# A change to a kernel

A Trainium2 kernel in Tile for eight cores. Each change is traced through the code before it is run; then its result is given, and at the end why.

## The inputs

From the reference program:

~~~python
kernel_name = 'mk_macaron_d1_jaxref_r4_16e6c2'
_drawn_inputs = setup_float32
def setup_float32(seed: int=0):
    np.random.seed(seed)
    _w = jnp.asarray
    def _L0_attn_setup():
        import jax, jax.numpy as jnp
        import numpy as np
        B, T, C = (4, 1024, 256)
        H = 16
        LS = 64
        EPS = 1e-06
        def rmsnorm(x, w):
            xf = x.astype(jnp.float32)
            y = xf * jax.lax.rsqrt(jnp.mean(xf * xf, axis=-1, keepdims=True) + EPS)
            return y.astype(x.dtype) * w
        key = jax.random.key(0)
        k1, k2, k3 = jax.random.split(key, 3)
        x = jax.random.normal(k1, (B, T, C), dtype=jnp.float32)
        w_qkv = jax.random.normal(k2, (C, 3 * C), dtype=jnp.float32) * (1.0 / np.sqrt(C))
        ln_w = jnp.ones((C,), dtype=jnp.float32)
        w_proj = jax.random.normal(k3, (C, C), dtype=jnp.float32) * (1.0 / np.sqrt(C))
        return {'x': x, 'w_qkv': w_qkv, 'ln_w': ln_w, 'w_proj': w_proj}
    _L0_attn_in = _L0_attn_setup()
    def _L0_ffn_setup():
        import jax, jax.numpy as jnp
        import numpy as np
        B, S, H = (4, 512, 256)
        E, K = (8, 2)
        I_R, I_S = (4 * H, 8 * H)
        CAP_FACTOR = 1.25
        SCALE = 1.0
        key = jax.random.key(0)
        ks = jax.random.split(key, 9)
        std = 0.02
        return {'x': jax.random.normal(ks[0], (B, S, H), jnp.float32), 'router_w': std * jax.random.normal(ks[1], (E, H), jnp.float32), 'rg': std * jax.random.normal(ks[2], (E, H, I_R), jnp.float32), 'ru': std * jax.random.normal(ks[3], (E, H, I_R), jnp.float32), 'rd': std * jax.random.normal(ks[4], (E, I_R, H), jnp.float32), 'sg': std * jax.random.normal(ks[5], (H, I_S), jnp.float32), 'su': std * jax.random.normal(ks[6], (H, I_S), jnp.float32), 'sd': std * jax.random.normal(ks[7], (I_S, H), jnp.float32)}
    _L0_ffn_in = _L0_ffn_setup()
    _d = {'L0_attn_x': _L0_attn_in['x'], 'L0_attn_w_qkv': _L0_attn_in['w_qkv'], 'L0_attn_ln_w': _L0_attn_in['ln_w'], 'L0_attn_w_proj': _L0_attn_in['w_proj'], 'L0_ffn_router_w': _L0_ffn_in['router_w'], 'L0_ffn_rg': _L0_ffn_in['rg'], 'L0_ffn_ru': _L0_ffn_in['ru'], 'L0_ffn_rd': _L0_ffn_in['rd'], 'L0_ffn_sg': _L0_ffn_in['sg'], 'L0_ffn_su': _L0_ffn_in['su'], 'L0_ffn_sd': _L0_ffn_in['sd']}
    _x0 = _d['L0_attn_x']
    _d['L0_attn_x'] = jax.random.normal(jax.random.fold_in(jax.random.key(0), 1), (2, 2048, 256), dtype=_x0.dtype)
    del _x0
    return _d
def setup_float32(seed=0):
    import zlib
    import numpy as np
    out = dict(_drawn_inputs(seed))
    spreads = {'L0_attn_ln_w': (1.0, 0.2)}
    factors = {'L0_ffn_router_w': 3.758, 'L0_ffn_rg': 3.293, 'L0_ffn_ru': 3.254, 'L0_ffn_rd': 3.248}
    for name, (base, spread) in spreads.items():
        noise = np.random.default_rng([zlib.crc32(name.encode()), seed]).standard_normal(out[name].shape)
        drawn = base * np.exp(spread * noise) if base else spread * noise
        out[name] = jnp.asarray(drawn.astype(out[name].dtype))
    for name, factor in factors.items():
        out[name] = (out[name] * factor).astype(out[name].dtype)
    return out
def setup_inputs():
    return {k: jnp.asarray(v).astype(jnp.bfloat16) for k, v in setup_float32(0).items()}
~~~

## The kernel

This version passes the check below. Parts that the changes do not touch are left out, as marked.

~~~python
from contextlib import nullcontext
import numpy as np
import ml_dtypes
import concourse.bass as bass
from concourse import mybir
from concourse.replica_groups import get_cc_xor_peer_info
F32 = mybir.dt.float32
BF = mybir.dt.bfloat16
FH = mybir.dt.float16
I32 = mybir.dt.int32
U32 = mybir.dt.uint32
ALU = mybir.AluOpType
ACTF = mybir.ActivationFunctionType
AX = mybir.AxisListType.X
GROUPS = [list(range(8))]
CORE = ("core_a", "core_b", "hbm")
EPS_LN = 1e-5
EPS_ATT = 1e-6
EPS_MOE = float(np.finfo(np.float32).eps)
NEG = -1e30
def input_shard_spec():
    return {
        "L0_attn_x": ("core_a", ("core_b", "hbm"), None),
        "L0_ffn_rg": (CORE, None, None),
        "L0_ffn_ru": (CORE, None, None),
        "L0_ffn_rd": (CORE, None, None),
    }
def _constants():
# ... lines 29 to 37 left out
    before = np.zeros((128, 15, 4, 8), np.float32)
# ... lines 39 to 47 left out
    causal = np.tile(causal1, (1, 8))
# ... lines 49 to 57 left out
    ca = np.concatenate([causal, basel.reshape(128, 1024), np.tile(caust, (1, 4))], axis=1).astype(
# ... lines 59 to 67 left out
    ebase = np.tile(640.0 * e8, 4)
# ... lines 69 to 80 left out
def kernel(tc, ins, outs):
# ... lines 82 to 95 left out
    ):
        with tc.high_priority():
            pid = nc.gpsimd.partition_id()
        xb = pp.tile([128, 4, 256], BF, name="xb")
# ... lines 100 to 102 left out
        cb = cp.tile([128, cb_np.shape[1]], BF, name="cb")
        nc.scalar.dma_start(out=cb[:], in_=cb_d[:, :])
        scr = cp.tile([128, 1], F32, name="scr")
        zeros = cp.tile([128, 512], BF, name="zeros")
        nc.vector.memset(zeros[:], 0.0)
        table = nc.scalar.activation(scr[:], zeros[:, 0:1], ACTF.Silu)
        cf = cp.tile([128, cf_np.shape[1]], F32, name="cf")
        ch = cp.tile([128, ch_np.shape[1]], FH, name="ch")
        lnw = cp.tile([128, 2], BF, name="lnw")
# ... lines 112 to 130 left out
        rw = cp.tile([8, 256], BF, name="rw")
        nc.sync.dma_start(out=rw[:], in_=ins["L0_ffn_router_w"][:, :])
        w_sg = wp.tile([128, 2, 2048], BF, name="w_sg")
        w_su = wp.tile([128, 2, 2048], BF, name="w_su")
        w_sd = wp.tile([128, 16, 256], BF, name="w_sd")
        w_rg = wp.tile([128, 2, 1024], BF, name="w_rg")
        w_ru = wp.tile([128, 2, 1024], BF, name="w_ru")
        w_rd = wp.tile([128, 8, 256], BF, name="w_rd")
        w_qkv = wp.tile([128, 2, 768], BF, name="w_qkv")
        w_pr = wp.tile([128, 2, 256], BF, name="w_pr")
        ca = cp.tile([128, ca_np.shape[1]], BF, name="ca")
# ... lines 142 to 150 left out
        def hold(w, src):
            nc.gpsimd.tensor_copy(w[(slice(0, 1), 0, slice(0, 1))], src)
        def load_routed(src):
            for w, n in ((w_rg, "rg"), (w_ru, "ru"), (w_rd, "rd")):
                hold(w, src)
                nc.sync.dma_start(out=w[:], in_=ins["L0_ffn_" + n][0].rearrange("(k p) i -> p k i", p=128))
        def load_rest(src):
            hold(w_sd, src)
            nc.sync.dma_start(out=w_sd[:], in_=ins["L0_ffn_sd"].rearrange("(k p) i -> p k i", p=128))
            hold(w_qkv, src)
            nc.sync.dma_start(out=w_qkv[:], in_=ins["L0_attn_w_qkv"].rearrange("(k p) i -> p k i", p=128))
            hold(w_pr, src)
            nc.sync.dma_start(out=w_pr[:], in_=ins["L0_attn_w_proj"].rearrange("(k p) i -> p k i", p=128))
            nc.gpsimd.tensor_copy(ca[0:1, 0:1], src)
            nc.sync.dma_start(out=ca[:], in_=ca_d[:, :])
        def warm(n):
            wps = ps.tile([128, 512], F32, name="wps", tag="gu", bufs=6)
            for _ in range(n):
                nc.tensor.matmul(wps[:], zeros[:, 0:128], zeros[:], start=True, stop=True)
        rwT = cp.tile([128, 2, 8], BF, name="rwT")
        rsum = cp.tile([128, 8], F32, name="rsum")
        osel = cp.tile([32, 4], BF, name="osel")
        before = cp.tile([32, 8, 32], BF, name="before")
        def router_setup():
            tp = ps.tile([128, 2, 8], BF, name="tp", tag="tp")
            for k in range(2):
                nc.tensor.transpose(tp[:, k, :], rw[:, k * 128 : (k + 1) * 128], ident[0:8, 0:8])
            nc.vector.tensor_copy(rwT[:], tp[:])
        def router_sums():
            rsp = ps.tile([128, 8], F32, name="rsp", tag="tp")
            for k in range(2):
                nc.tensor.matmul(rsp[:], ones, rwT[:, k, :], start=k == 0, stop=k == 1)
            nc.vector.tensor_copy(rsum[:], rsp[:])
        def core_setup():
            with tc.issue_after(pows[-1].ins):
                nc.gpsimd.tensor_copy(osel[:], oselc[:, bass.ds(pid * 4, 4)])
                nc.gpsimd.tensor_copy(
                    before[:].rearrange("p c x -> p (c x)"), beforec[:, bass.ds((7 - pid) * 32, 256)]
                )
        iotaw = cp.tile([128, 128, 8], FH, name="iotaw")
        hmask = cp.tile([128, 2, 8, 64], FH, name="hmask")
        lnq = cp.tile([128, 2], F32, name="lnq")
        vbd = pp.tile([128, 4, 2, 8, 2, 17], FH, name="vbd")
        every = pp.tile([128, 4, 8, 256], BF, name="every")
        def list_setup():
            nc.vector.tensor_copy(iotaw[:], iota0.unsqueeze(2).broadcast_to((128, 128, 8)))
        def late_setup():
            with tc.issue_after(pows[-1].ins):
                nc.gpsimd.memset(vbd[:], 0.0)
                nc.gpsimd.memset(vbd[0:64, :, :, :, 0, 16:17], 1.0)
                nc.gpsimd.memset(vbd[64:128, :, :, :, 1, 16:17], 1.0)
            nc.vector.tensor_tensor(lnq[:], lnw[:], lnw[:], ALU.mult)
            nc.vector.tensor_scalar(lnq[:], lnq[:], 0.25, None, ALU.mult)
            for k in range(2):
                nc.vector.tensor_scalar(
                    hmask[:, k].rearrange("p h c -> p (h c)"), hmaskc, lnq[:, k : k + 1], None, ALU.mult
                )
# ... lines 208 to 214 left out
        def powm(out_ap, in_ap, n):
            with tc.high_priority():
                pows.append(nc.gpsimd.tensor_tensor(out_ap, in_ap, mhalf[:, 0:n], ALU.pow))
        def ln_stats(xt, mv, tiles):
            for t in tiles:
                st = wk.tile([128, 6], F32, name="st", tag="st", bufs=4)
                nc.vector.bn_stats(st[:], xt[:, t, :])
                nc.vector.bn_aggr(mv[:, t, :], st[:])
        def ln_rstd(mv, rstd, t0, n):
            ve = wk.tile([128, n], F32, name="ve", tag="ve%d" % n, bufs=4)
            nc.vector.tensor_scalar(ve[:], mv[:, t0 : t0 + n, 1], EPS_LN, None, ALU.add)
            powm(rstd[:, t0 : t0 + n], ve[:], n)
        def ln_apply(xt, xln, mv, rstd, t, eng):
            return eng.tensor_scalar(
                xln, xt[:, t, :], mv[:, t, 0:1], rstd[:, t : t + 1], ALU.subtract, ALU.mult
            )
        def transposed(xln, xlnT, t):
            tp = ps.tile([128, 2, 128], FH, name="tp", tag="tp")
            for k in range(2):
                nc.tensor.transpose(tp[:, k, :], xln[:, t, k * 128 : (k + 1) * 128], identh)
            nc.scalar.copy(xlnT[:, :, t * 128 : (t + 1) * 128], tp[:])
        def glu(w_g, w_u, k_it, rhsT, n, hT):
            for it in range(k_it):
                s = slice(it * 128, (it + 1) * 128)
                gu = ps.tile([128, 2, 256], F32, name="gu", tag="gu", bufs=6)
                for w, o in ((w_g, gu[:, 0, :n]), (w_u, gu[:, 1, :n])):
                    for k in range(2):
                        nc.tensor.matmul(o, w[:, k, s], rhsT[:, k, :n], start=k == 0, stop=k == 1)
                a = wk.tile([128, 512], F32, name="a", tag="silu", bufs=5)
                nc.scalar.activation(a[:, :n], gu[:, 0, :n], ACTF.Silu)
                last = nc.vector.tensor_tensor(hT[:, it, :n], gu[:, 1, :n], a[:, :n], ALU.mult)
            return last
        def ffn(layer, xt, xln, xlnT, mv, rstd, xraw=None, front=None):
            L = str(layer)
            rows = nc.dram_tensor("rows" + L, (128, 8, 1024), FH)
            eo = nc.dram_tensor("eo" + L, (8, 128, 1280), BF)
            b48 = (128, 4, 8)
            b248 = (128, 2, 4, 8)
            lg = wk.tile([128, 4, 8], F32, name="lg")
            mx = pp.tile([128, 4, 8], F32, name="mx", tag="mx")
            is01 = pp.tile([128, 2, 4, 8], F32, name="is01", tag="is01")
            selT = pp.tile([32, 128], BF, name="selT", tag="selT")
            selA = pp.tile([32, 8, 128], BF, name="selA", tag="selA")
            hS = pp.tile([128, 16, 512], BF, name="hS", tag="hS")
            xg = pp.tile([128, 5, 256], FH, name="xg", tag="xg")
            idx = wk.tile([128, 2, 4], I32, name="idx")
            wv = wk.tile([128, 2, 4], F32, name="wv")
            d = {}
            def router_logits():
                lp = ps.tile([128, 4, 8], F32, name="lp", tag="tp")
                for t in range(4):
                    ts = slice(t * 128, (t + 1) * 128)
                    for k in range(2):
                        src = xlnT if xraw is None else xraw
                        nc.tensor.matmul(lp[:, t, :], src[:, k, ts], rwT[:, k, :], start=k == 0, stop=k == 1)
                d["lp"] = lp
            def router_offset():
                mw = wk.tile([128, 4, 8], F32, name="mw")
                nc.vector.tensor_tensor(
                    mw[:], mv[:, :, 0:1].broadcast_to(b48), rsum[:].unsqueeze(1).broadcast_to(b48), ALU.mult
                )
                d["mw"] = mw
            def router_top2():
# ... lines 278 to 281 left out
                mi = wk.tile([128, 4, 8], U32, name="mi")
# ... lines 283 to 292 left out
                sel = wk.tile([128, 4, 8], BF, name="sel")
                d["sel"] = sel
                nc.vector.tensor_tensor(sel[:], is01[:, 0], is01[:, 1], ALU.add)
            def selection_transposed():
                sel = d["sel"]
                sT = ps.tile([32, 128], F32, name="sT", tag="tp")
                nc.tensor.matmul(sT[:], sel[:].rearrange("p t e -> p (t e)"), ident, start=True, stop=True)
                nc.vector.tensor_copy(selT[:], sT[:])
# ... lines 301 to 317 left out
            def own_column():
                op = ps.tile([128, 8, 4], F32, name="op", tag="tp")
                for c in range(8):
                    nc.tensor.matmul(op[:, c, :], selA[:, c, :], osel[:], start=True, stop=True)
                own = wk.tile([128, 32], BF, name="own")
                nc.vector.tensor_copy(own[:], op[:].rearrange("p c t -> p (c t)"))
                d["own"] = own
            def own_places():
                own = d["own"]
                pp2 = ps.tile([128, 2, 32], F32, name="pp2", tag="tp")
                nc.tensor.matmul(pp2[:, 0, :], ones, own[:], start=True, stop=True)
                nc.tensor.matmul(pp2[:, 1, :], tri2, own[:], start=True, stop=True)
                scn = wk.tile([128, 32], F32, name="scn")
                nc.vector.tensor_tensor_scan(scn[:], scanm, pp2[:, 0, :], 0.0, ALU.mult, ALU.add)
                val = wk.tile([128, 32], I32, name="val")
                nc.vector.scalar_tensor_tensor(val[:], scn[:], 4095.0, pp2[:, 1, :], ALU.add, ALU.add)
                lo_i = wk.tile([128, 32], I32, name="lo_i")
                nc.vector.tensor_scalar(lo_i[:], val[:], 127, None, ALU.bitwise_and)
                hi = wk.tile([128, 32], I32, name="hi")
                nc.vector.tensor_scalar(hi[:], val[:], 7, None, ALU.arith_shift_right)
                lo = wk.tile([128, 32], FH, name="lo")
                nc.vector.tensor_copy(lo[:], lo_i[:])
                hoh = wk.tile([128, 5, 32], FH, name="hoh")
# ... lines 341 to 347 left out
                rh = wk.tile([128, 5, 32], FH, name="rh")
                nc.vector.tensor_tensor(rh[:], hoh[:], rowid.unsqueeze(1).broadcast_to(b532), ALU.mult)
                d["lo"], d["rh"] = lo, rh
                d["lp2"] = ps.tile([128, 5], F32, name="lp2", tag="tp")
            def one_hot(jb):
                oh = wk.tile([128, 128, 8], FH, name="oh", tag="oh", bufs=4)
                nc.vector.tensor_tensor(
                    oh[:],
                    iotaw[:],
                    d["lo"][:, jb * 8 : jb * 8 + 8].unsqueeze(1).broadcast_to((128, 128, 8)),
                    ALU.is_equal,
                )
                d["oh", jb] = oh
            def place(jb):
                for j in range(8 * jb, 8 * jb + 8):
                    nc.tensor.matmul(
                        d["lp2"][:], d["oh", jb][:, :, j % 8], d["rh"][:, :, j], start=j == 0, stop=j == 31
                    )
            def fetch():
                lst = wk.tile([128, 5], I32, name="lst")
# ... lines 368 to 379 left out
            def pe(it, c0=0, n=512, eng=None):
                s = slice(it * 128, (it + 1) * 128)
                if n == 256:
                    gu = ps.tile([128, 2, 256], F32, name="gu", tag="gu", bufs=6)
                    g, u = gu[:, 0, :], gu[:, 1, :]
                else:
                    g = ps.tile([128, 512], F32, name="g", tag="gu", bufs=6)[:]
                    u = ps.tile([128, 512], F32, name="u", tag="gu", bufs=6)[:]
                for w, o in ((w_sg, g), (w_su, u)):
                    for k in range(2):
                        nc.tensor.matmul(o, w[:, k, s], xlnT[:, k, c0 : c0 + n], start=k == 0, stop=k == 1)
                a = wk.tile([128, 512], F32, name="a", tag="silu", bufs=5)
                silus.append(nc.scalar.activation(a[:, :n], g, ACTF.Silu))
                if eng is not None:
                    us = wk.tile([128, 256], F32, name="us", tag="us", bufs=3)
# ... lines 395 to 398 left out
            def mul(it, c0=0, n=512):
                if (it, c0) not in ua:
                    return
                u, a = ua.pop((it, c0))
                nc.vector.scalar_tensor_tensor(hS[:, it, c0 : c0 + n], u, 0.5, a[:, :n], ALU.mult, ALU.mult)
            def token_scale():
                ms = wk.tile([128, 4], F32, name="ms")
                nc.vector.tensor_tensor(ms[:], rstd[:], rstd[:], ALU.mult)
                nc.vector.tensor_tensor(ms[:], ms[:], mv[:, :, 1], ALU.mult)
                nc.vector.tensor_scalar(ms[:], ms[:], EPS_MOE, None, ALU.add)
                r2 = wk.tile([128, 4], F32, name="r2")
                powm(r2[:], ms[:], 4)
                d["r2"] = r2
            def combine_weights():
                r2 = d["r2"]
                if xraw is not None:
                    nc.vector.tensor_tensor(r2[:], r2[:], rstd[:], ALU.mult)
                dd = wk.tile([128, 4], F32, name="dd")
                nc.vector.tensor_tensor(dd[:], mx[:, :, 0], mx[:, :, 1], ALU.subtract)
                nc.vector.tensor_tensor(dd[:], dd[:], r2[:], ALU.mult)
                th = wk.tile([128, 4], F32, name="th")
                nc.scalar.activation(th[:], dd[:], ACTF.Tanh, scale=0.5)
                hw = wk.tile([128, 2, 4], F32, name="hw")
                d["th"], d["hw"] = th, hw
            def carry():
                cap = ps.tile([32, 128], F32, name="cap", tag="tp")
                for c in range(8):
                    nc.tensor.matmul(cap[:], before[:, c, :], selA[:, c, :], start=c == 0, stop=c == 7)
                d["cap"] = cap
            def token_places():
                th, hw = d["th"], d["hw"]
                nc.vector.tensor_scalar(hw[:, 0], th[:], 0.25, 0.25, ALU.mult, ALU.add)
                nc.vector.tensor_scalar(hw[:, 1], th[:], -0.25, 0.25, ALU.mult, ALU.add)
                car = wk.tile([32, 1], F32, name="car")
                nc.vector.tensor_reduce(car[:], d["cap"][:], AX, ALU.add)
                posT = wk.tile([32, 128], F32, name="posT")
                nc.vector.tensor_tensor_scan(posT[:], onesf[0:32, :], selT[:], car[:], ALU.mult, ALU.add)
                posh = wk.tile([32, 128], FH, name="posh")
                nc.vector.tensor_scalar(posh[:], posT[:], -1.0, 1000.0, ALU.add, ALU.min)
                d["posh"] = posh
            def token_index():
                pt2 = ps.tile([128, 32], FH, name="pt2", tag="tp")
                nc.tensor.transpose(pt2[:], d["posh"][:], identh[0:32, 0:32])
                po = wk.tile([128, 32], I32, name="po")
                nc.vector.tensor_copy(po[:], pt2[:])
                hio = wk.tile([128, 32], I32, name="hio")
                nc.vector.tensor_scalar(hio[:], po[:], 7, None, ALU.arith_shift_right)
                va = wk.tile([128, 4, 8], F32, name="va")
                nc.vector.tensor_scalar(va[:].rearrange("p t e -> p (t e)"), po[:], 640.0, None, ALU.is_lt)
                r1 = wk.tile([128, 32], F32, name="r1")
                nc.vector.scalar_tensor_tensor(r1[:], hio[:], -639.0, ebase, ALU.mult, ALU.add)
                va2 = wk.tile([128, 2, 4, 8], F32, name="va2")
                nc.vector.tensor_tensor(va2[:], is01[:], va[:].unsqueeze(1).broadcast_to(b248), ALU.mult)
                ro = wk.tile([128, 4, 8], F32, name="ro")
# ... lines 453 to 455 left out
                vs = wk.tile([128, 2, 4], F32, name="vs")
                nc.vector.tensor_reduce(vs[:], va2[:], AX, ALU.add)
                rr = wk.tile([128, 2, 4, 8], F32, name="rr")
                nc.vector.tensor_tensor(rr[:], va2[:], ro[:].unsqueeze(1).broadcast_to(b248), ALU.mult)
                nc.vector.tensor_tensor(wv[:], d["hw"][:], vs[:], ALU.mult)
                idxf = wk.tile([128, 2, 4], F32, name="idxf")
# ... lines 462 to 466 left out
            def ahead(n, lag=3, eng=None):
                for _ in range(n):
                    pe(*half[done[0]], eng=eng)
                    done[0] += 1
                    behind(lag)
            def behind(lag):
                while done[1] < done[0] - lag:
                    mul(*half[done[1]])
                    done[1] += 1
# ... lines 476 to 561 left out
            def down(t, ks=range(16)):
                if ks[0] == 0:
                    acc[t] = ps.tile([128, 256], F32, name="dp", tag="gu", bufs=6)
# ... lines 565 to 574 left out
            def own_tokens():
                token_places()
                token_index()
                for t in range(4):
                    for i in range(2):
                        nc.gpsimd.tensor_scalar(wdiag[:, t, i, :], identh, wv[:, i, t : t + 1], None, ALU.mult)
            wdiag = pp.tile([128, 4, 2, 128], FH, name="wdiag", tag="wdiag")
            eos = pp.tile([128, 5, 256], BF, name="eos", tag="eos")
# ... lines 583 to 586 left out
            ) as cc:
                for ch_, (i0, ni) in enumerate(chunks):
                    n = ni * 128
                    xgT = wk.tile([128, 2, 256], FH, name="xgT", tag="xgT")
                    tp = ps.tile([128, 2, 256], FH, name="tp", tag="tp")
# ... lines 592 to 599 left out
                    hR = wk.tile([128, 8, 256], BF, name="hR", tag="hR")
                    last = glu(w_rg, w_ru, 8, xgT, n, hR)
                    for i in range(ni):
                        ep = ps.tile([128, 256], F32, name="ep", tag="gu", bufs=6)
# ... lines 604 to 621 left out
            def gather(t, only=None, yg=None):
                if yg is None:
                    yg = wk.tile([128, 2, 256], BF, name="yg", tag="yg", bufs=4)
                for i in range(2) if only is None else (only,):
                    gather_one(yg, i, t)
                return yg
            def gather_one(yg, i, t):
                nc.gpsimd.indirect_dma_start(
                    out=yg[:, i, :],
                    out_offset=None,
                    in_=eo_v,
                    in_offset=bass.IndirectOffsetOnAxis(ap=idx[:, i, t : t + 1], axis=0),
                )
            def combine(t, yg):
                for i in range(2):
                    nc.tensor.matmul(acc[t][:], wdiag[:, t, i, :], yg[:, i, :], start=False, stop=i == 1)
                return acc[t]
            def rest(n):
                ahead(min(n, total - done[0]), 1)
                behind(0)
            yield gather, combine, down, rest
        def tile_steps(t, h, xt, xnew, xlnT2):
# ... lines 644 to 656 left out
            xl = wk.tile([128, 1, 256], FH, name="xl", bufs=4)
            st = wk.tile([128, 6], F32, name="st", tag="st", bufs=4)
            ve = wk.tile([128, 1], F32, name="ve", tag="ve1", bufs=4)
# ... lines 660 to 675 left out
            tp = ps.tile([128, 2, 128], FH, name="tp", tag="tp")
# ... lines 677 to 679 left out
            xT = wk.tile([128, 2, 256], FH, name="xT", bufs=4)
# ... lines 681 to 686 left out
            qk = ps.tile([128, 512], F32, name="qk", tag="gu", bufs=6)
# ... lines 688 to 690 left out
            ssq = wk.tile([128, 2], F32, name="ssq", bufs=4)
            sqj = wk.tile([128, 256], BF, name="sqj", bufs=4)
# ... lines 693 to 697 left out
            rqk = wk.tile([128, 2], F32, name="rqk", bufs=4)
            nc.vector.tensor_scalar(ssq[:], ssq[:], 1.0 / 256, EPS_ATT, ALU.mult, ALU.add)
            yield "rqk", "G", 664, (("ssq",),), None, ()
            powm(rqk[:], ssq[:], 2)
            qn = wk.tile([128, 256], FH, name="qn", bufs=3)
            kn = wk.tile([128, 256], FH, name="kn", bufs=3)
            yield "qn", "D", 392, (("rqk",),), None, ()
            nc.vector.tensor_scalar(qn[:], qk[:, 0:256], rqk[:, 0:1], None, ALU.mult)
            yield "kn", "A", 358, (("qn",),), None, ("qk%d" % t,)
            nc.scalar.activation(kn[:], qk[:, 256:512], ACTF.Copy, scale=rqk[:, 1:2])
            yield "tq", "P", 264, (("kn",), ("qn",)), ("tp", "tq%d" % t), ()
            tq = ps.tile([128, 4, 128], FH, name="tq", tag="tp")
            for i in range(4):
                nc.tensor.transpose(
                    tq[:, i, :], (qn, kn)[i // 2][:, i % 2 * 128 : i % 2 * 128 + 128], identh
                )
            yield "qT", "A", 478, (("tq",),), None, ("tq%d" % t,)
            qkT = wk.tile([128, 4, 128], FH, name="qkT", bufs=4)
            nc.scalar.copy(qkT[:], tq[:])
            kbd = wk.tile([128, 2, 2, 8, 64], FH, name="kbd", bufs=3)
            nm = wk.tile([128, 16], F32, name="nm", bufs=4)
            S, ST = {}, {}
            h.update(kbd=kbd, qkT=qkT, ST=ST)
            for k in range(2):
                yield "kb%d" % k, "D", 602, (("qT",),), None, ()
                shape = (128, 2, 8, 64)
                nc.vector.tensor_tensor(
                    kbd[:, k],
                    qkT[:, 2 + k, :].rearrange("p (g c) -> p g c", g=2).unsqueeze(2).broadcast_to(shape),
                    hmask[:, k].unsqueeze(1).broadcast_to(shape),
                    ALU.mult,
                )
                yield "S%d" % k, "P", 635, (("kb%d" % k,),), ("gu", "S%d%d" % (k, t)), ()
                S[k] = ps.tile([128, 512], F32, name="S", tag="gu", bufs=6)
                nc.tensor.matmul(S[k][:], ident, causal, start=True, stop=False, skip_group_check=True)
                for g in range(2):
                    nc.tensor.matmul(
                        S[k][64 * g : 64 * g + 64, :],
                        qkT[:, k, 64 * g : 64 * g + 64],
                        kbd[:, k, g].rearrange("p h c -> p (h c)"),
                        start=False,
                        stop=True,
                        skip_group_check=True,
                    )
            for k in range(2):
                yield "nm%d" % k, "D", 598, (("S%d" % k,),), None, ("S%d%d" % (k, t),)
                nc.vector.tensor_reduce(
                    nm[:, 8 * k : 8 * k + 8], S[k][:].rearrange("p (h c) -> p h c", c=64), AX, ALU.max, negate=True
                )
            nmb = wk.tile([128, 2, 16], BF, name="nmb", bufs=4)
            yield "nb", "D", 290, (("nm1",), ("nm0",)), None, ()
            nc.vector.tensor_copy(nmb[:, 0, :], nm[:])
            nc.vector.tensor_tensor(nmb[:, 1, :], nm[:], nmb[:, 0, :], ALU.subtract)
            yield "nt", "P", 66, (("nb",),), ("tp", "nt%d" % t), ()
            nt = ps.tile([128, 128], F32, name="nt", tag="tp")
            nc.tensor.matmul(nt[64:96, :], nmb[:].rearrange("p a h -> p (a h)"), ident, start=True, stop=True)
            yield "ca", "A", 158, (("nt",),), None, ("nt%d" % t,)
            nc.scalar.copy(baser[64:96, t, :], nt[64:96, :])
            PT = wk.tile([128, 8, 128], FH, name="PT", bufs=3)
            for k in range(2):
                yield "U%d" % k, "P", 264, (("ca",), ("T%d" % k,)), None, ()
                for a in range(4):
                    nc.tensor.matmul(
                        ST[k][:, a, :], basel[:, 4 * k + a, :], baser[0:96, t, :], start=False, stop=True,
                        skip_group_check=True,
                    )
                yield "e%d" % k, "A", 478, (("U%d" % k,),), None, ("T%d%d" % (k, t),)
                nc.scalar.activation(PT[:, 4 * k : 4 * k + 4, :], ST[k][:], ACTF.Exp)
            yield "yp", "P", 357, (("e0",), ("e1",), ("vb",)), ("gu", "yp%d" % t), ()
            yp = ps.tile([128, 8, 34], F32, name="yp", tag="gu", bufs=6)
            for a in range(8):
                for g in range(2):
                    nc.tensor.matmul(
                        yp[64 * g : 64 * g + 64, a, :],
                        PT[:, a, 64 * g : 64 * g + 64],
                        vbd[:, t, g, a].rearrange("p h d -> p (h d)"),
                        start=True,
                        stop=True,
                    )
            ypv = yp[:].rearrange("p a (h d) -> p (a h) d", h=2)
            rec = wk.tile([128, 16], F32, name="rec", bufs=4)
            yield "rec", "D", 165, (("yp",),), None, ()
            nc.vector.reciprocal(rec[:], ypv[:, :, 16])
            y = wk.tile([128, 16, 16], FH, name="y", bufs=4)
            yield "y", "D", 335, (("rec",),), None, ("yp%d" % t,)
            nc.vector.tensor_tensor(
                y[:], ypv[:, :, 0:16], rec[:].unsqueeze(2).broadcast_to((128, 16, 16)), ALU.mult
            )
            yield "ty", "P", 132, (("y",),), ("tp", "ty%d" % t), ()
            ty = ps.tile([128, 2, 128], FH, name="ty", tag="tp")
            yf = y[:].rearrange("p h d -> p (h d)")
            for k in range(2):
                nc.tensor.transpose(ty[:, k, :], yf[:, k * 128 : (k + 1) * 128], identh)
            yield "yT", "A", 264, (("ty",),), None, ("ty%d" % t,)
            yT = wk.tile([128, 2, 128], FH, name="yT", bufs=4)
            nc.scalar.copy(yT[:], ty[:])
            if t == 3:
                yield "tab", "A", 1380, (("yT",),), None, ()
                nc.scalar.activation(scr[:], yT[:, 0, 0:1], ACTF.Silu)
            yield "op", "P", 262, (("yT",),), ("gu", "op%d" % t), ()
            op = ps.tile([128, 256], F32, name="op", tag="gu", bufs=6)
            for k in range(2):
                nc.tensor.matmul(op[:], yT[:, k, :], w_pr[:, k, :], start=k == 0, stop=k == 1)
            yield "x2", "D", 335, (("op",), ("x1",)), None, ("op%d" % t,)
            nc.vector.tensor_tensor(xnew[:, t, :], op[:], xt[:, t, :], ALU.add)
            st2 = wk.tile([128, 6], F32, name="st", tag="st", bufs=4)
            ve2 = wk.tile([128, 1], F32, name="ve", tag="ve1", bufs=4)
            yield "st2", "D", 331, (("x2",),), None, ()
            nc.vector.bn_stats(st2[:], xnew[:, t, :])
            yield "mv2", "D", 75, (("st2",),), None, ()
            nc.vector.bn_aggr(mvf[:, t, :], st2[:])
            yield "ve2", "D", 70, (("mv2",),), None, ()
            nc.vector.tensor_scalar(ve2[:], mvf[:, t : t + 1, 1], EPS_LN, None, ALU.add)
            yield "rs2", "G", 505, (("ve2",),), None, ()
            powm(rsf[:, t : t + 1], ve2[:], 1)
            yield "xm", "D", 323, (("rs2",),), None, ()
            ln_apply(xnew, xln[1][:, t, :], mvf, rsf, t, nc.vector)
            yield "tm", "P", 132, (("xm",),), ("tp", "tm%d" % t), ()
            tp2 = ps.tile([128, 2, 128], FH, name="tp", tag="tp")
            for k in range(2):
                nc.tensor.transpose(tp2[:, k, :], xln[1][:, t, k * 128 : (k + 1) * 128], identh)
            yield "xm2", "A", 264, (("tm",),), None, ("tm%d" % t,)
            nc.scalar.copy(xlnT2[:, :, t * 128 : (t + 1) * 128], tp2[:])
        def tile_copy(t, h, xt):
            yield "x1", "A", 264, (("xl",),), None, ("acc%d" % t,)
            nc.scalar.copy(xt[:, t, :], h["xp"][:])
        def tile_values(t, h):
            yield "vp", "P", 524, (("xT",),), ("gu", "vp%d" % t), ()
            vp = ps.tile([128, 2, 256], F32, name="vp", tag="gu", bufs=6)
            for g in range(2):
                for k in range(2):
                    nc.tensor.matmul(
                        vp[:, g, :],
                        h["xT"][:, k, g * 128 : (g + 1) * 128],
                        w_qkv[:, k, 512:768],
                        start=k == 0,
                        stop=k == 1,
                    )
            yield "vb", "A", 528, (("vp",),), None, ("vp%d" % t,)
            vv = vp[:].rearrange("p g (a h d) -> p (g a) h d", h=2, d=16)
            for hp in range(2):
                r = slice(64 * hp, 64 * hp + 64)
                nc.scalar.copy(
                    vbd[r, t, :, :, hp, 0:16].rearrange("p g a d -> p (g a) d"), vv[r, :, hp, :]
                )
        def tile_scores(t, h):
            for k in range(2):
                yield "T%d" % k, "P", 373, (("kb%d" % k,),), ("gu", "T%d%d" % (k, t)), ()
                ST = ps.tile([128, 4, 128], F32, name="ST", tag="gu", bufs=6)
                h["ST"][k] = ST
                for a in range(4):
                    for g in range(2):
                        nc.tensor.matmul(
                            ST[:, a, 64 * g : 64 * g + 64],
                            h["kbd"][:, k, g, 2 * a : 2 * a + 2, :].rearrange("p h c -> p (h c)"),
                            h["qkT"][:, k, 64 * g : 64 * g + 64],
                            start=a == 0 and g == 0,
                            stop=False,
                            skip_group_check=True,
                        )
        def interleave(streams, free, done, live):
            late = {"PA": 197, "PD": 193, "DP": 165, "DD": 60, "DG": 155, "GD": 70, "AP": 179, "AD": 141,
                    "AA": 60, "GA": 100, "DA": 128, "PP": 30, "GP": 100}
            room = {"gu": 6, "tp": 2}
            freed = {"gu": [0] * (room["gu"] - len(live)), "tp": [0, 0]}
            kind = {key: "gu" for key in live}
            heads = {}
            seen = 0
            for i, (gen, wait, _) in enumerate(streams):
                heads[i] = next(gen, None)
            while any(h is not None for h in heads.values()):
                best = None
                for i, h in heads.items():
                    if h is None:
                        continue
                    name, eng, ns, needs, takes, frees = h
                    start = free[eng]
                    for need in needs:
                        key = (streams[i][2], need[0])
                        if key not in done:
                            key = need[0]
                        if key not in done:
                            start = None
                            break
                        end, by = done[key]
                        start = max(start, end + (need[1] if len(need) > 1 else late.get(by + eng, 150)))
                    if start is None:
                        continue
                    if takes is not None:
                        if not freed[takes[0]]:
                            continue
                        start = max(start, min(freed[takes[0]]) + 150)
                    rank = (start + streams[i][1], i)
                    if best is None or rank < best[0]:
                        best = (rank, i, start)
                _, i, start = best
                name, eng, ns, needs, takes, frees = heads[i]
                if takes is not None:
                    freed[takes[0]].remove(min(freed[takes[0]]))
                    kind[takes[1]] = takes[0]
                free[eng] = start + ns
                i_ns = streams[i][2]
                done[(i_ns, name)] = (start + ns, eng)
                if (i_ns, name) in ((3, "tab"), (1, "xm2")):
                    seen += 1
                    if seen == 2:
                        done["*z"] = (start + ns, eng)
                if name[0] == "*":
                    done[name[1:]] = (start + ns, eng)
                for key in frees:
                    freed[kind[key]].append(start + ns)
                heads[i] = next(streams[i][0], None)
        x1 = pp.tile([128, 4, 256], F32, name="x1")
        x2 = pp.tile([128, 4, 256], F32, name="x2")
        x3 = pp.tile([128, 4, 256], BF, name="x3")
        xln = [pp.tile([128, 4, 256], FH, name="xln%d" % i) for i in range(2)]
        xlnT = [pp.tile([128, 2, 512], FH, name="xlnT%d" % i) for i in range(2)]
        mv = [pp.tile([128, 4, 2], F32, name="mv%d" % i) for i in range(3)]
        rstd = [pp.tile([128, 4], F32, name="rstd%d" % i) for i in range(3)]
        xraw = pp.tile([128, 2, 512], BF, name="xraw")
        def raw_transposed(t0, t1):
            for t in range(t0, t1):
                tp = ps.tile([128, 2, 128], BF, name="tp", tag="tp")
                for k in range(2):
                    nc.tensor.transpose(tp[:, k, :], xb[:, t, k * 128 : (k + 1) * 128], ident)
                nc.scalar.copy(xraw[:, :, t * 128 : (t + 1) * 128], tp[:])
        def start():
            warm(4)
            for h in range(2):
                ln_stats(xb, mv[0], range(2 * h, 2 * h + 2))
                ln_rstd(mv[0], rstd[0], 2 * h, 2)
            raw_transposed(0, 2)
            warm(1)
            router_setup()
            raw_transposed(2, 4)
            list_setup()
            router_sums()
        def normalise0(t0, t1):
            for t in range(t0, t1):
                ln_apply(xb, xln[0][:, t, :], mv[0], rstd[0], t, nc.vector)
        def transposed0(t0, t1):
            for t in range(t0, t1):
                transposed(xln[0], xlnT[0], t)
        gather0, combine0, down0, rest0 = next(ffn(0, xb, xln[0], xlnT[0], mv[0], rstd[0], xraw, (start, normalise0, transposed0)))
        x1p = {}
        yg0 = {t: gather0(t) for t in range(2)}
        with tc.manual_schedule(engines={mybir.EngineType.PE}):
            down0(0)
            down0(1)
            rest0(32)
        second = ffn(1, x2, xln[1], xlnT[1], mv[2], rstd[2])
        next(second)
        def first_rest():
            for t in range(2, 4):
                for i, ks in enumerate((range(5), range(5, 11), range(11, 16))):
                    name = ("*dp%d" if i == 2 else "dp%%d%d" % i) % t
                    yield name, "P", 750, (), ("gu", "acc%d" % t) if i == 0 else None, ()
                    down0(t, ks)
        def second_ahead():
            for i in range(8):
                yield "z%d" % i, "P", 525, (("*z",),), None, ()
                second.send(1)
        engines = {
            mybir.EngineType.PE,
            mybir.EngineType.DVE,
            mybir.EngineType.Activation,
            mybir.EngineType.Pool,
        }
        hs = [{} for _ in range(4)]
        with tc.manual_schedule(engines=engines):
            interleave(
                [(tile_steps(t, hs[t], x1, x2, xlnT[1]), 0, t) for t in range(4)]
                + [(tile_copy(t, hs[t], x1), 200, t) for t in range(4)]
                + [(tile_values(t, hs[t]), 100, t) for t in range(4)]
                + [(tile_scores(t, hs[t]), 100, t) for t in range(4)]
                + [(first_rest(), 200, 4), (second_ahead(), 200, 5)],
                {"P": 61550, "A": 61900, "D": 62500, "G": 61540},
                {"g0": (61000, "G"), "g1": (62900, "G")},
                ("acc0", "acc1"),
            )
        gather1, combine1, down1, rest1 = second.send(0)
        ov = out.rearrange("b s c -> (b s) c").rearrange("(r t p) c -> p t r c", r=8, p=128)
        order = tc.manual_schedule
        both = {mybir.EngineType.PE, mybir.EngineType.DVE}
        def finish_tile(t, yg):
            xp = combine1(t, yg)
            nc.vector.tensor_tensor(x3[:, t, :], xp[:], x2[:, t, :], ALU.add)
        def deliver(tiles):
            n = len(tiles)
            own = every[:, tiles[0] : tiles[-1] + 1]
            with tc.collective(replica_groups=GROUPS, shared_outs=[own], sems=n, stream="out%d" % tiles[0]) as cc:
                for arm in tc.SwitchCoreId([mybir.EngineType.Pool, mybir.EngineType.SP], n=256):
                    rank = arm.logical % 8
                    peer = get_cc_xor_peer_info(arm.logical, rank, node_id_4=arm.node_id_4)
                    for i, t in enumerate(tiles):
                        cc.remote_dma(
                            every[:, t, rank, :],
                            x3[:, t, :],
                            remote_sem=cc.sems[i],
                            pid=peer.peer_pid,
                            routing_id=peer.peer_routing_id,
                            dma_engine_mask=peer.peer_dma_mask,
                        )
                    if rank == 0:
                        total = 0
                        for r in range(8):
                            src = get_cc_xor_peer_info(arm.logical + r, r, node_id_4=arm.node_id_4)
                            total += src.peer_dma_mask.bit_count()
                        for i, t in enumerate(tiles):
                            cc.wait_inc(cc.sems[i], total, acquire=[every[:, t]])
                        for t in tiles:
                            for h in range(2):
                                rs = slice(4 * h, 4 * h + 4)
                                nc.sync.dma_start(out=ov[:, t, rs], in_=every[:, t, rs])
        ygs = {t: gather1(t) for t in range(3)}
        with order(engines=both):
            down1(0)
            down1(1)
            rest1(32)
            finish_tile(0, ygs[0])
            down1(2)
        deliver([0])
        ygs[3] = gather1(3)
        with order(engines=both):
            finish_tile(1, ygs[1])
            down1(3)
            finish_tile(2, ygs[2])
            finish_tile(3, ygs[3])
        deliver([1, 2, 3])
~~~

## The check

Each version is built for the chip and then run in the instruction-level simulator with its race detector on. The run must end, and the outputs must be finite and agree with the reference within bounds. A version can fail by a data race, a semaphore race, a deadlock, NaN or inf, wrong values, a read of memory that it has not written, or a refusal by the build. The simulator fills memory that was never written with NaN and refuses most reads of bytes that still belong to an earlier tile. Tile gives a tile its slot at its first write; tiles of one tag take their slots in the order in which the code first writes them, while other ready work may be reordered; a deadlock over slots is found when the kernel is built.

## Change 1, to the kernel above

~~~diff
--- before.py
+++ after.py
@@ -898,9 +898,9 @@
                 free[eng] = start + ns
                 i_ns = streams[i][2]
                 done[(i_ns, name)] = (start + ns, eng)
-                if (i_ns, name) in ((3, "tab"), (1, "xm2")):
+                if (i_ns, name) in ((3, "tab"), (0, "xm2"), (1, "xm2")):
                     seen += 1
-                    if seen == 2:
+                    if seen == 3:
                         done["*z"] = (start + ns, eng)
                 if name[0] == "*":
                     done[name[1:]] = (start + ns, eng)
@@ -966,7 +966,7 @@
         hs = [{} for _ in range(4)]
         with tc.manual_schedule(engines=engines):
             interleave(
-                [(tile_steps(t, hs[t], x1, x2, xlnT[1]), 0, t) for t in range(4)]
+                [(tile_steps(t, hs[t], x1, x2, xlnT[1]), 300 - 100 * t, t) for t in range(4)]
                 + [(tile_copy(t, hs[t], x1), 200, t) for t in range(4)]
                 + [(tile_values(t, hs[t]), 100, t) for t in range(4)]
                 + [(tile_scores(t, hs[t]), 100, t) for t in range(4)]
~~~

### Trace

1. The diff, hunk by hunk.
 - Hunk 1, in `interleave`: the tuple of counted steps grows from `(3, "tab"), (1, "xm2")` to three entries with `(0, "xm2")`, and the threshold goes from 2 to 3. It decides when `done["*z"]` is written. No tile, bank or semaphore is named.
 - Hunk 2, in the call: the bias of `tile_steps` stream t goes from 0 to `300 - 100 * t`, that is 300, 200, 100, 0. It alters the `rank` used to pick the next step, and so the emission order on PE, DVE, Activation and Pool under `manual_schedule`, and the order in which tags "gu", "tp" and the wk tags are first written.

2. Does `*z` still get set? Keys are `(i_ns, name)` with `i_ns = streams[i][2]`. Namespaces 0..3 belong to tile streams; "xm2" and "tab" are yielded only by `tile_steps`, "tab" only for `t == 3`. Each of (3,"tab"), (0,"xm2"), (1,"xm2") is recorded once, so seen reaches exactly 3 and `*z` is written once. None of the three needs a z step: `tile_steps` needs no z key. The z steps take `None` slots in the model and need `("*z",)`, looked up first as `(5,"*z")`, then as `"*z"`. Closed by `if seen == 3`.

3. Do the z steps use data not yet written? `second.send(1)` runs lines left out; `pe` reads `xlnT[:, k, c0 : c0 + n]`, and the half order is among the lines left out. With 256-column halves, columns 0..255 are tiles 0 and 1, written by "xm2" of tiles 0 and 1. Before, only tile 1's xm2 was counted; now both must have been emitted. The new condition is stricter, so reads come after writes in the code. With reversed tile bias tile 1 may be emitted ahead of tile 0, and the added entry covers that.

4. Generator semantics: the code after a yield runs at the following `next`, which happens when that step is chosen: `heads[i] = next(streams[i][0], None)` after picking. So is "xm2"'s copy emitted before `*z` opens the z steps? The copy of the chosen step runs in that `next`, in the same iteration, before another stream is picked. For z0, `second.send(1)` runs when z0 is chosen, later. Closed.

5. Does the modelled choice deadlock? A stream with a tag need is skipped when `freed` is empty. "gu" has 6 - 2 = 4 entries at first. Holders: vp, qk, S0, S1, T0, T1, yp, op, acc2, acc3. The choice is by start plus bias; shifts of at most 300 ns alter which takers come first. If all heads were blocked, `best` would be None and `_, i, start = best` would raise. Can this happen? acc0 and acc1 are freed by "x1" of tiles 0 and 1 and acc2, acc3 by "x1" of tiles 2 and 3.

6. Follow "gu" by hand. g0 and g1 are done at 61000 and 62900; presumably the first combines need them in left-out lines. Tiles 2 and 3 need dp through `first_rest`, bias 200: acc2 and acc3 take two of the four, leaving two until acc0/acc1 go. qk of tile 0 takes one; it frees at "kn". S0 frees at "nm0", T0 at "e0", after U0, which needs "ca", "nt", "nb", and thus nm1 and S1. So a tile holding T0 and T1 needs S1 to advance. The order inside `tile_steps` issues S0 and S1 before nm0; T k needs kb k, so T0 at bias 100 can be taken before S1. One tile wants up to S0, S1, T0, T1 at once, plus vp; with two tiles in flight the six slots could all be T's and S's.

7. Can six be held with no advance? S0 and S1 of one tile, once both taken, free through nm0 and nm1, which need nothing from slots. A blocked state needs all six held by T's, S0's with S1 pending, qk's waiting, or acc's. qk frees through kn, after sq, ssq, rqk and qn, none of which takes a "gu" or "tp" slot; vp frees through vb. T's free needs nt (tp), U needs both. Six from two tiles, S0, T0 and T1 of each: a tile with T0 and T1 but S1 pending needs "gu". T1 needs kb1, emitted after S0 in the stream, and S1 immediately follows kb1. So T1 may precede S1. Stall would need two tiles at that point. Tile biases of 300 to 0 keep tiles staggered: tiles 0 and 1 begin on gathers 61000 and 62900, later tiles on later gathers, about 1 to 2 µs apart.

8. Tile 0's bias of 300 now exceeds the T bias of 100, so T0 of tile 0 may outrank S1, where before S1 won. T's are then taken earlier, with S1 behind. For tile 0, needs: qk freed, S0, T0, T1, S1: four slots, beside acc2, acc3: six, with acc0 freed by x1. That fits; S0 also frees at nm0, though nm0 follows S1. Later tiles have smaller bias, and tile 3 is unchanged against T.

9. Real slots follow emission order: a tag's tile takes its slot at first write, and the model emits a taker only after a freeing step has been emitted. On in-order queues each release is emitted earlier than its taker, so no cycle arises. The "tp" pair is handled likewise.

10. The wk tags are not modelled: `qn`, `kn`, `kbd`, `PT` have bufs=3 for four tiles. The fourth qn write waits for one of the first three tiles' tq. If four tiles wrote kbd before any had finished T, the fourth kb0, on DVE, would wait for a PE T1 of any one of the three tiles written. Each such T1 needs kb1 of its tile on DVE; if all three are queued behind the fourth tile's kb0, a cycle. The gather stagger of 1 to 2 µs against a 300 ns bias makes the earliest tile's kb1 come well before. PT: the fourth e0 waits for the first yp, also staggered and needing only "vb".

11. Tag "st" and "ve1" have bufs=4, with xm-stage reuse by `st2`; readers follow directly in the same stream. Tile xl bufs=4 is one per tile. Closed.

12. PSUM correctness: T's accumulation into its own bank starts with `start=a == 0 and g == 0` and U follows by need `("T%d" % k,)`. `baser[64:96, t, :]` is per tile. Dependencies are tracked by Tile, so reordering changes timing only.

13. Weighing: values and races are unaffected; the riskiest place is slot order under the reversed bias, with "gu" closed largely by `if not freed[takes[0]]` and kbd's three buffers by the gather stagger. The added `(0, "xm2")` guards the z reads. The remaining risk is a build deadlock over kbd or an exhausted "gu" model. A pass is forecast.

Verdict before the run: it passes the check (chance of passing: 77 in 100).

### Result

The version passed the check.

## Why change 1 passed

A near version read memory that it had not written, or went out of bounds:

~~~text
concourse.bass_interp.WorkerFailure: Worker process crashed during simulation: 1 (exit code 1), 2 (exit code 1), 3 (exit code 1), 4 (exit code 1), 5 (exit code 1), 6 (exit code 1), 7 (exit code 1), 8 (exit code 1)
Worker 1 raised RuntimeError: Attempt to read data for sbuf tensor xlnT1_160 (id: 38) accessed memory that's partially uninitialized
(The other workers' errors are in this exception's `raised`, and on stderr.)
~~~

From that version to this one:

~~~diff
--- before.py
+++ after.py
@@ -899,7 +899,7 @@
                 i_ns = streams[i][2]
                 done[(i_ns, name)] = (start + ns, eng)
-                if (i_ns, name) in ((3, "tab"), (1, "xm2")):
+                if (i_ns, name) in ((3, "tab"), (0, "xm2"), (1, "xm2")):
                     seen += 1
-                    if seen == 2:
+                    if seen == 3:
                         done["*z"] = (start + ns, eng)
                 if name[0] == "*":
~~~

The fragile place is the link between `second_ahead` and the second layer's transposed activations. `pe` reads `xlnT[:, k, c0 : c0 + n]`, and for the second layer that tile is `xlnT[1]`. Its columns are filled one tile at a time by step "xm2": `nc.scalar.copy(xlnT2[:, :, t * 128 : (t + 1) * 128], tp2[:])`. The z steps wait only for `*z`.

A half of 256 columns starting at 0 spans tiles 0 and 1. With the biases `300 - 100 * t`, which are added to each step's start, tile 0 ranks behind tile 1 at equal starts, so tile 1's "xm2" can be emitted before tile 0's. The near version has those biases but counts only `(3, "tab"), (1, "xm2")` with `seen == 2`. It can therefore emit a z step before tile 0's copy, and a read emitted before its write has no producer to wait for. Its message names `xlnT1_160` as "partially uninitialized", which fits missing columns of tile 0; the message names no instruction, but the repair moves only the moment at which `*z` is set, and in the printed code only the z steps need it, so a z step's read is the one mended.

Here `(0, "xm2")` and `seen == 3` put both copies in the code before any z read, and Tile then orders the pair. The order in which `half` lists its pieces is left out. The rule comes from the code and the message.

On a chip. No chip run of this version is shown, and a pass in the simulator leaves that open.

The trace in hindsight. The forecast was right. Step 3 decided it: both copies "must have been emitted", with tile 1 possibly ahead of tile 0; step 4 closed the emission order. Step 13 is misweighted: it calls "the riskiest place" "slot order under the reversed bias", while the near run failed on the `xlnT1_160` read that step 3 had treated. Step 12 is false in "reordering changes timing only": emission order decides which writer a read depends on, and the near version failed by that. Steps 7 and 10 argue from an estimated stagger, not a full run of `interleave`. Step 7 is false in that the biases "keep tiles staggered": they hold tile 0 back and so narrow the stagger of the gathers. Step 8 miscounts: four slots beside acc2 and acc3 fit in six only once acc1 is freed as well as acc0. Step 9's claim that "the model emits a taker only after a freeing step has been emitted" does not cover the z steps, which pass `None` although `pe` writes a tile of tag "gu". Step 10 says that yp needs only "vb", but it also needs "e0", "e1" and a "gu" slot; steps 3 and 6 partly rest on left-out lines. The pass settles the build doubts over "gu" and `kbd` for this version.

To carry over. When a change reorders code emission through a list scheduler's biases, check that every gate for a multi-tile read counts the writer of each tile it spans, not merely the one that used to come last.
